# A change to a kernel

A Trainium2 kernel in Tile. Each change is traced through the code before it is run; then its result is given, and at the end why.

## The inputs

From the reference program:

~~~python
kernel_name = 'mk_hybrid_d1_jaxref_r8_817ec0'
~~~

The reference program's inputs, by name, type and shape:

~~~text
L0_attn_a_data: float32 [2, 512, 512]
L0_attn_a_mask: int32 [512, 512]
L0_attn_a_weight: float32 [512, 512]
L0_attn_a_bias: float32 [512]
L0_attn_b_in_proj_w: float32 [18560, 512]
L0_attn_b_conv_w: float32 [10240, 1, 4]
L0_attn_b_conv_b: float32 [10240]
L0_attn_b_dt_bias: float32 [128]
L0_attn_b_A_log: float32 [128]
L0_attn_b_D: float32 [128]
L0_attn_b_norm_w: float32 [8192]
L0_attn_b_out_proj_w: float32 [512, 8192]
L0_ffn_gate_w: int32 [512, 1792]
L0_ffn_gate_z: int32 [4, 1792]
L0_ffn_gate_s: float32 [4, 1792]
L0_ffn_up_w: int32 [512, 1792]
L0_ffn_up_z: int32 [4, 1792]
L0_ffn_up_s: float32 [4, 1792]
L0_ffn_down_w: int32 [1792, 512]
L0_ffn_down_z: int32 [14, 512]
L0_ffn_down_s: float32 [14, 512]
~~~

## The kernel

This version passes the check below. Lines that stand in the diff are not repeated here, as marked.

~~~python
from contextlib import ExitStack
import concourse.bass as bass
import concourse.tile as tile
from concourse import mybir
from concourse.masks import make_identity
from concourse._compat import with_exitstack
F32 = mybir.dt.float32
I32 = mybir.dt.int32
AF = mybir.ActivationFunctionType
ALU = mybir.AluOpType
AX = mybir.AxisListType
P = 128
NTOK = 1024
NT = NTOK // P
SEQ = 512
NCH = SEQ // P
DIM = 512
KC = DIM // P
# ... lines 19 to 25 stand in the diff
FF = 1792
NFC = FF // P
SLAB = 256
NSLAB = FF // SLAB
EPS = 1e-5
PP = 2
@with_exitstack
def kernel_body(
    ctx: ExitStack,
    tc: tile.TileContext,
    x_in: bass.AP,
    mask_t: bass.AP,
    w_t: bass.AP,
    bias: bass.AP,
    win_t: bass.AP,
    conv_w: bass.AP,
    conv_b: bass.AP,
    dt_bias: bass.AP,
    a_log: bass.AP,
    d_skip: bass.AP,
    norm_w: bass.AP,
    wo_t: bass.AP,
    gate_w: bass.AP,
    gate_z: bass.AP,
    gate_s: bass.AP,
    up_w: bass.AP,
    up_z: bass.AP,
    up_s: bass.AP,
    down_w: bass.AP,
    down_z: bass.AP,
    down_s: bass.AP,
    out: bass.AP,
):
    nc = tc.nc
    const = ctx.enter_context(tc.tile_pool(name="const", bufs=1))
    keep = ctx.enter_context(tc.tile_pool(name="keep", bufs=1))
    small = ctx.enter_context(tc.tile_pool(name="small", bufs=4))
    psum = ctx.enter_context(tc.tile_pool(name="psum", bufs=2, space=bass.MemoryType.PSUM))
    x_sb = keep.tile([P, NT, DIM], F32, name="x_sb")
    xn_t = keep.tile([P, KC, NTOK], F32, name="xn_t")
    for t in range(NT):
        nc.sync.dma_start(x_sb[:, t, :], x_in[t * P : (t + 1) * P, :])
    ident = const.tile([P, P], F32, name="ident")
    make_identity(nc, ident)
    ones = const.tile([P, P], F32, name="ones")
    nc.gpsimd.memset(ones, 1.0)
    tri = const.tile([P, P], F32, name="tri")
    nc.gpsimd.memset(tri, 1.0)
# ... lines 74 to 90 stand in the diff
        mv = small.tile([P, 2], F32, name="mv")
# ... lines 92 to 98 stand in the diff
            nc.tensor.transpose(pt[:, kc, :], xn[:, kc * P : (kc + 1) * P], ident)
        nc.scalar.copy(xn_t[:, :, t * P : (t + 1) * P], pt)
    def block_sparse():
        with tc.tile_pool(name="bs", bufs=1) as pool:
            wt = pool.tile([P, KC, DIM], F32, name="wt")
            mk = pool.tile([P, KC, DIM], I32, name="mk")
            bias_b = pool.tile([P, DIM], F32, name="bias_b")
            nc.sync.dma_start(mk, mask_t.rearrange("(kc p) n -> p kc n", p=P))
            nc.sync.dma_start(wt, w_t.rearrange("(kc p) n -> p kc n", p=P))
            nc.sync.dma_start(bias_b, bias.to_broadcast([P, DIM]))
            bd = pool.tile([P, P], F32, name="bd")
            nc.vector.memset(bd, 0.0)
            for i in range(4):
                nc.vector.memset(bd[32 * i : 32 * i + 32, 32 * i : 32 * i + 32], 1.0)
# ... lines 113 to 119 stand in the diff
            wv = wt.rearrange("p kc (b j) -> p (kc b) j", j=32)
            nc.vector.tensor_tensor(wv, wv, on.unsqueeze(2).to_broadcast([P, NB, 32]), ALU.mult)
            for t in range(NT):
# ... lines 123 to 129 stand in the diff
                        lhsT=xn_t[:, kc, t * P : (t + 1) * P],
                        rhs=wt[:, kc, :],
                        start=(kc == 0),
                        stop=(kc == KC - 1),
                    )
                nc.vector.tensor_add(x_sb[:, t, :], x_sb[:, t, :], po)
    def ffn(which, last):
        with tc.tile_pool(name=f"ffn{which}", bufs=1) as pool, tc.tile_pool(
            name=f"ffw{which}", bufs=2
        ) as wp:
            for t in range(NT):
                layernorm(t, pool)
            h_t = pool.tile([P, NFC, NTOK], F32, name="h_t")
            down = pool.tile([P, NFC, DIM], F32, name="down")
            def dequant(dst, w, z, s, shape):
                wi = wp.tile(shape, I32, name="wi", bufs=3)
                zi = wp.tile(shape, I32, name="zi", bufs=3)
                sf = wp.tile(shape, F32, name="sf", bufs=3)
                nc.sync.dma_start(wi, w)
                nc.sync.dma_start(zi, z.partition_broadcast(P))
                nc.sync.dma_start(sf, s.partition_broadcast(P))
                nc.vector.tensor_tensor(dst, wi, zi, ALU.subtract)
                nc.gpsimd.tensor_tensor(dst, dst, sf, ALU.mult)
            for s in range(NSLAB):
                cols = slice(s * SLAB, (s + 1) * SLAB)
                dq = []
                for nm, w, z, sc in (("gq", gate_w, gate_z, gate_s), ("uq", up_w, up_z, up_s)):
                    q = wp.tile([P, KC, SLAB], F32, tag=nm, name=nm)
                    dequant(
                        q,
                        w[:, cols].rearrange("(kc p) i -> p kc i", p=P),
                        z[:, cols],
                        sc[:, cols],
                        [P, KC, SLAB],
                    )
                    dq.append(q)
                gq, uq = dq
                for j in range(SLAB // P):
# ... lines 168 to 175 stand in the diff
                                    ps,
                                    lhsT=q[:, kc, j * P : (j + 1) * P],
                                    rhs=xn_t[:, kc, toks],
                                    start=(kc == 0),
                                    stop=(kc == KC - 1),
                                )
                        sg = wp.tile([P, SEQ], F32, name="sg", bufs=3)
                        nc.scalar.activation(sg, pg, AF.Silu)
                        nc.vector.tensor_mul(h_t[:, fc, toks], sg, pu)
                rows = slice(s * SLAB, (s + 1) * SLAB)
                grps = slice(s * (SLAB // P), (s + 1) * (SLAB // P))
                dequant(
                    down[:, grps, :],
                    down_w[rows, :].rearrange("(j p) n -> p j n", p=P),
                    down_z[grps, :],
                    down_s[grps, :],
# ... lines 192 to 198 stand in the diff
                        lhsT=h_t[:, fc, t * P : (t + 1) * P],
                        rhs=down[:, fc, :],
                        start=(fc == 0),
                        stop=(fc == NFC - 1),
                    )
                nc.vector.tensor_add(x_sb[:, t, :], x_sb[:, t, :], po)
                if last:
                    nc.sync.dma_start(out[t * P : (t + 1) * P, :], x_sb[:, t, :])
# ... lines 207 to 212 stand in the diff
            nw = sc.tile([P, NCT], F32, name="nw")
            nc.sync.dma_start(cw, conv_w.rearrange("p (t k) -> p t k", k=4))
            nc.sync.dma_start(cb, conv_b)
# ... lines 216 to 241 stand in the diff
                            nc.tensor.matmul(
                                pd[:, c, :],
                                lhsT=xn_t[:, kc, t * P : (t + 1) * P],
                                rhs=wdt[:, kc, :],
                                start=(kc == 0),
                                stop=(kc == KC - 1),
                            )
                    nc.vector.tensor_tensor(
                        v[:, b * NCH : (b + 1) * NCH, :],
                        pd,
# ... lines 252 to 297 stand in the diff
                    )
                return ps
            def conv_silu(ps, t, dst):
                a = wrk.tile([P, SEQ], F32, tag="tmp", name="conv", bufs=3)
                nc.scalar.activation(a, ps, AF.Identity, bias=cb[:, t : t + 1], scale=cw[:, t, 3:4])
                for s in range(1, 4):
                    nc.vector.scalar_tensor_tensor(
                        a[:, s:], ps[:, : SEQ - s], cw[:, t, 3 - s : 4 - s], a[:, s:], ALU.mult, ALU.add
# ... lines 306 to 369 stand in the diff
                for c in range(NCH):
# ... lines 371 to 387 stand in the diff
                        pst[:, c].rearrange("p h d -> p (h d)"),
                        lhsT=b_tok[:, c, :],
                        rhs=x_dec[:, c].rearrange("p h d -> p (h d)"),
# ... lines 391 to 397 stand in the diff
                        nc.vector.scalar_tensor_tensor(
                            state[:, c, hh, :],
                            state[:, c - 1, hh, :],
                            e_last[:, b, c - 1, h0 + hh : h0 + hh + 1],
                            pst[:, c, hh, :],
# ... lines 403 to 451 stand in the diff
                        )
                    if ph == 0:
# ... lines 454 to 485 stand in the diff
                    ms[:, t : t + 1],
                    lhsT=sq_acc[:, b, c * P : (c + 1) * P],
                    rhs=ones[:, 0:1],
                    start=True,
                    stop=True,
                )
            rn = small.tile([P, NT], F32, name="rn")
            rsqrt(rn, ms, 1.0 / INTER)
            for t in range(NT):
                nc.vector.scalar_tensor_tensor(
                    x_sb[:, t, :], acc[:, t, :], rn[:, t : t + 1], x_sb[:, t, :], ALU.mult, ALU.add
                )
    block_sparse()
    ffn(0, False)
    mixer()
    ffn(1, True)
def _layout(i):
    import numpy as np
    def c(a):
        return np.ascontiguousarray(a)
    conv = i["L0_attn_b_conv_w"]
    tiles = conv.shape[0] // P
    return [
        ("x", c(i["L0_attn_a_data"]).reshape(NTOK, DIM)),
        ("mask_t", c(i["L0_attn_a_mask"].T)),
        ("w_t", c(i["L0_attn_a_weight"].T)),
        ("bias", c(i["L0_attn_a_bias"]).reshape(1, DIM)),
        ("win_t", c(i["L0_attn_b_in_proj_w"].T)),
        ("conv_w", c(conv.reshape(tiles, P, 4).transpose(1, 0, 2)).reshape(P, tiles * 4)),
        ("conv_b", c(i["L0_attn_b_conv_b"].reshape(tiles, P).T)),
        ("dt_bias", c(i["L0_attn_b_dt_bias"]).reshape(1, H)),
        ("a_log", c(i["L0_attn_b_A_log"]).reshape(1, H)),
        ("d_skip", c(np.repeat(i["L0_attn_b_D"], HD).reshape(NCT, P).T)),
        ("norm_w", c(i["L0_attn_b_norm_w"].reshape(NCT, P).T)),
        ("wo_t", c(i["L0_attn_b_out_proj_w"].T)),
        *[
            (f"{m}_{k}", c(i[f"L0_ffn_{m}_{k}"]))
            for m in ("gate", "up", "down")
            for k in ("w", "z", "s")
        ],
    ]
def kernel(**inputs):
    import numpy as _np
    import concourse.bacc as _bacc
    from concourse.bass_utils import run_bass_kernel_spmd as _run
    nc = _bacc.Bacc("TRN2", target_bir_lowering=False, num_devices=1)
    arrays, args = {}, []
    for name, a in _layout({k: _np.asarray(v) for k, v in inputs.items()}):
        arrays[f"in_{name}_dram"] = a
        args.append(
            nc.dram_tensor(f"in_{name}_dram", a.shape, mybir.dt.from_np(a.dtype), kind="ExternalInput").ap()
        )
    args.append(nc.dram_tensor("out_0_dram", (NTOK, DIM), F32, kind="ExternalOutput").ap())
    with tile.TileContext(nc) as tc:
        kernel_body(tc, *args)
    r = _run(nc, [arrays], core_ids=[0])
    return r.results[0]["out_0_dram"].reshape(2, SEQ, DIM)
~~~

## The check

Each version is built for the chip and then run in the instruction-level simulator with its race detector on. The run must end, and the outputs must be finite and agree with the reference within bounds. A version can fail by a data race, a semaphore race, a deadlock, NaN or inf, wrong values, a read of memory that it has not written, or a refusal by the build. The simulator fills memory that was never written with NaN and refuses most reads of bytes that still belong to an earlier tile. Tile gives a tile its slot at its first write; tiles of one tag take their slots in the order in which the code first writes them, while other ready work may be reordered; a deadlock over slots is found when the kernel is built. The race detector takes semaphore waits and drains, with what follows from them, as order. Queue order serves between TensorE's matmuls and transposes, except in the row-tile case below; on another engine it does not order a compute instruction's write after an earlier compute instruction's read, whatever the distance. It also counts as data races, when nothing orders them, two engines on one PSUM bank and 32-partition quadrant, reads included; two matmuls from different row tiles of one tiling mode into one bank and quadrant; and two Pool instructions in which different Q7 cores both read or both write the same 16 partitions, the cores being counted from each operand's start partition. A wait on an engine's compute instruction covers its earlier compute instructions. Most reads of SBUF or PSUM bytes last written under another tensor's name are refused, padding included.

## Change 1, to the kernel above

~~~diff
--- before.py
+++ after.py
@@ -19,7 +19,6 @@
 H = 128
 HD = 64
 G = 8
-HG = H // G
 INTER = H * HD
 NCT = INTER // P
 CTG = NCT // G
@@ -74,17 +73,12 @@
     nc.gpsimd.affine_select(
         out=tri, in_=tri, compare_op=ALU.is_ge, fill=0.0, base=0, pattern=[[1, P]], channel_multiplier=-1
     )
-    sel = const.tile([HG, HG, P], F32, name="sel")
-    nc.gpsimd.memset(sel, 0.0)
-    nc.gpsimd.affine_select(
-        out=sel, in_=sel, compare_op=ALU.not_equal, fill=1.0, base=0, pattern=[[-1, HG], [0, P]], channel_multiplier=1
-    )
     eps = const.tile([P, 1], F32, name="eps")
     nc.gpsimd.memset(eps, EPS)
     def rsqrt(dst, src, scale):
         nc.scalar.activation(dst, src, AF.Sqrt, bias=eps, scale=scale)
         nc.vector.reciprocal(dst, dst)
-    def layernorm(t, pool):
+    def layernorm(t, pool, tag="xn", bufs=2):
         xt = x_sb[:, t, :]
         stats = small.tile([P, 6], F32, name="stats")
         nc.vector.bn_stats(stats, xt)
@@ -92,7 +86,7 @@
         nc.vector.bn_aggr(mv, stats)
         rstd = small.tile([P, 1], F32, name="rstd")
         rsqrt(rstd, mv[:, 1:2], 1.0)
-        xn = pool.tile([P, DIM], F32, name="xn", bufs=2)
+        xn = pool.tile([P, DIM], F32, tag=tag, name="xn", bufs=bufs)
         nc.vector.tensor_scalar(xn, xt, mv[:, 0:1], rstd, ALU.subtract, ALU.mult)
         pt = psum.tile([P, KC, P], F32, tag="tr", name="ln_tr")
         for kc in range(KC):
@@ -113,7 +107,7 @@
             NB = KC * DIM // 32
             rows = pool.tile([P, NB], F32, name="rows")
             nc.vector.tensor_reduce(rows, mk.rearrange("p kc (b j) -> p (kc b) j", j=32), AX.X, ALU.add)
-            pb = psum.tile([P, NB], F32, tag="bc", name="pb")
+            pb = psum.tile([P, NB], F32, tag="tr", name="pb")
             nc.tensor.matmul(pb, lhsT=bd, rhs=rows, start=True, stop=True)
             on = pool.tile([P, NB], F32, name="on")
             nc.vector.tensor_scalar(on, pb, 0.0, None, ALU.is_gt)
@@ -123,7 +117,7 @@
                 layernorm(t, pool)
             for t in range(NT):
                 nc.gpsimd.tensor_add(x_sb[:, t, :], x_sb[:, t, :], bias_b)
-                po = psum.tile([P, DIM], F32, tag="proj", name="bs_o")
+                po = psum.tile([P, DIM], F32, tag="proj", name="bs_o", bufs=3)
                 for kc in range(KC):
                     nc.tensor.matmul(
                         po,
@@ -168,8 +162,8 @@
                     fc = s * (SLAB // P) + j
                     for half in range(2):
                         toks = slice(half * SEQ, (half + 1) * SEQ)
-                        pg = psum.tile([P, SEQ], F32, tag="proj", name="pg")
-                        pu = psum.tile([P, SEQ], F32, tag="bc", name="pu")
+                        pg = psum.tile([P, SEQ], F32, tag="proj", name="pg", bufs=3)
+                        pu = psum.tile([P, SEQ], F32, tag="tr", name="pu")
                         for ps, q in ((pg, gq), (pu, uq)):
                             for kc in range(KC):
                                 nc.tensor.matmul(
@@ -192,7 +186,7 @@
                     [P, SLAB // P, DIM],
                 )
             for t in range(NT):
-                po = psum.tile([P, DIM], F32, tag="yo", name="ffn_o")
+                po = psum.tile([P, DIM], F32, tag="yo", name="ffn_o", bufs=3)
                 for fc in range(NFC):
                     nc.tensor.matmul(
                         po,
@@ -207,6 +201,7 @@
     def mixer():
         with ExitStack() as st:
             sc = st.enter_context(tc.tile_pool(name="sc", bufs=1))
+            dram = st.enter_context(tc.tile_pool(name="dram", bufs=1, space=bass.MemoryType.DRAM))
             cw = sc.tile([P, (INTER + 2 * G * P) // P, 4], F32, name="cw")
             cb = sc.tile([P, (INTER + 2 * G * P) // P], F32, name="cb")
             dsk = sc.tile([P, NCT], F32, name="dsk")
@@ -216,26 +211,27 @@
             nc.sync.dma_start(dsk, d_skip)
             nc.sync.dma_start(nw, norm_w)
             dt = sc.tile([P, NT, H], F32, name="dt")
-            acs = sc.tile([P, NT, H], F32, name="acs")
+            nacs = sc.tile([P, NT, H], F32, name="nacs")
             dec = sc.tile([P, 2, NCH - 1, H], F32, name="dec")
             e_last = sc.tile([P, 2, NCH - 2, H], F32, name="e_last")
-            adt = sc.tile([P, NT, H], F32, name="adt")
-            with tc.tile_pool(name="dtp", bufs=1) as pool:
-                for t in range(NT):
-                    layernorm(t, pool)
-                wdt = pool.tile([P, KC, H], F32, name="wdt")
+            acs_d = dram.tile([H, NTOK], F32, name="acs_d")
+            acc = sc.tile([P, NT, DIM], F32, name="acc")
+            sq_acc = sc.tile([P, 2, SEQ], F32, name="sq_acc")
+            nc.gpsimd.memset(sq_acc, 0.0)
+            def step_sizes(pool):
+                wdt = pool.tile([P, KC, H], F32, tag="tmp", name="wdt", bufs=3)
                 nc.sync.dma_start(
                     wdt, win_t[:, 2 * INTER + 2 * G * P :].rearrange("(kc p) h -> p kc h", p=P)
                 )
-                dtb = pool.tile([P, H], F32, name="dtb")
+                row = pool.tile([P, 2, H], F32, tag="y", name="row", bufs=2)
+                dtb, aneg = row[:, 0, :], row[:, 1, :]
                 nc.sync.dma_start(dtb, dt_bias.to_broadcast([P, H]))
-                aneg = pool.tile([P, H], F32, name="aneg")
                 nc.sync.dma_start(aneg, a_log.to_broadcast([P, H]))
                 nc.scalar.activation(aneg, aneg, AF.Exp)
                 nc.vector.tensor_scalar(aneg, aneg, -1.0, None, ALU.mult)
-                v = pool.tile([P, NT, H], F32, name="v")
+                v = pool.tile([P, NT, H], F32, tag="bc", name="v", bufs=3)
                 for b in range(2):
-                    pd = psum.tile([P, NCH, H], F32, tag="proj", name="pd")
+                    pd = psum.tile([P, NCH, H], F32, tag="tr", name="pd")
                     for c in range(NCH):
                         t = b * NCH + c
                         for kc in range(KC):
@@ -252,46 +248,63 @@
                         dtb.unsqueeze(1).to_broadcast([P, NCH, H]),
                         ALU.add,
                     )
-                e = pool.tile([P, NT, H], F32, name="e")
-                u = pool.tile([P, NT, H], F32, name="u")
-                r = pool.tile([P, NT, H], F32, name="r")
+                e = pool.tile([P, NT, H], F32, tag="bc", name="e", bufs=3)
+                u = pool.tile([P, NT, H], F32, tag="bc", name="u", bufs=3)
                 nc.scalar.activation(e, v, AF.Abs)
                 nc.scalar.activation(e, e, AF.Exp, scale=-1.0)
                 nc.vector.tensor_scalar(u, e, 1.0, None, ALU.add)
-                nc.vector.scalar_tensor_tensor(r, u, -1.0, e, ALU.add, ALU.subtract)
+                nc.vector.scalar_tensor_tensor(e, u, -1.0, e, ALU.add, ALU.subtract)
                 nc.scalar.activation(dt, u, AF.Ln)
                 nc.vector.reciprocal(u, u)
-                nc.vector.tensor_mul(r, r, u)
-                nc.vector.tensor_sub(dt, dt, r)
+                nc.vector.tensor_mul(e, e, u)
+                nc.vector.tensor_sub(dt, dt, e)
                 nc.vector.scalar_tensor_tensor(dt, v, 0.0, dt, ALU.max, ALU.add)
+                adt = pool.tile([P, NT, H], F32, tag="bc", name="adt", bufs=3)
                 nc.vector.tensor_tensor(
                     adt, dt, aneg.unsqueeze(1).to_broadcast([P, NT, H]), ALU.mult
                 )
+                return adt
+            def decays(pool, adt):
+                for b in range(2):
+                    acs_t = pool.tile([H, SEQ], F32, tag="tmp", name="acs_t", bufs=3)
+                    pt = psum.tile([H, SEQ], F32, tag="tr", name="pacs")
+                    for c in range(NCH):
+                        nc.tensor.matmul(
+                            pt[:, c * P : (c + 1) * P],
+                            lhsT=adt[:, b * NCH + c, :],
+                            rhs=tri,
+                            start=True,
+                            stop=True,
+                        )
+                    nc.vector.tensor_copy(acs_t, pt)
+                    nc.sync.dma_start(acs_d[:, b * SEQ : (b + 1) * SEQ], acs_t)
                 for b in range(2):
                     cs = slice(b * NCH, (b + 1) * NCH)
-                    pa = psum.tile([P, NCH, H], F32, tag="proj", name="pa")
-                    pl = psum.tile([P, NCH, H], F32, tag="bc", name="pl")
+                    pa = psum.tile([P, NCH, H], F32, tag="tr", name="pa")
+                    pl = psum.tile([P, NCH, H], F32, tag="yo", name="pl", bufs=3)
                     nc.tensor.matmul(pa, lhsT=tri, rhs=adt[:, cs, :], start=True, stop=True)
                     nc.tensor.matmul(pl, lhsT=ones, rhs=adt[:, cs, :], start=True, stop=True)
-                    nc.scalar.copy(acs[:, cs, :], pa)
+                    nc.vector.tensor_scalar(nacs[:, cs, :], pa, -1.0, None, ALU.mult)
                     nc.vector.tensor_tensor(
-                        dec[:, b], pl[:, : NCH - 1], acs[:, b * NCH : (b + 1) * NCH - 1, :], ALU.subtract
+                        dec[:, b], pl[:, : NCH - 1], nacs[:, b * NCH : (b + 1) * NCH - 1, :], ALU.add
                     )
                     nc.scalar.activation(dec[:, b], dec[:, b], AF.Exp)
                     nc.scalar.activation(e_last[:, b], pl[:, 1 : NCH - 1], AF.Exp)
-            acc = sc.tile([P, NT, DIM], F32, name="acc")
-            sq_acc = sc.tile([P, 2, SEQ], F32, name="sq_acc")
-            nc.gpsimd.memset(sq_acc, 0.0)
             wts = st.enter_context(tc.tile_pool(name="wts", bufs=2))
             grp = st.enter_context(tc.tile_pool(name="grp", bufs=2))
             act = st.enter_context(tc.tile_pool(name="act", bufs=2))
             wrk = st.enter_context(tc.tile_pool(name="wrk", bufs=2))
-            def project(w, col, b):
-                ps = psum.tile([P, SEQ], F32, tag="proj", name="proj")
+            def load_in(name, ct):
+                w = wts.tile([P, KC, P], F32, tag=name, name=name, bufs=3)
+                col = ct * P
+                nc.sync.dma_start(w, win_t[:, col : col + P].rearrange("(kc p) c -> p kc c", p=P))
+                return w
+            def project(w, b):
+                ps = psum.tile([P, SEQ], F32, tag="proj", name="proj", bufs=3)
                 for kc in range(KC):
                     nc.tensor.matmul(
                         ps,
-                        lhsT=w[:, kc, col : col + P],
+                        lhsT=w[:, kc, :],
                         rhs=xn_t[:, kc, b * SEQ : (b + 1) * SEQ],
                         start=(kc == 0),
                         stop=(kc == KC - 1),
@@ -306,64 +319,55 @@
                     )
                 nc.scalar.activation(dst, a, AF.Silu)
             def group(g):
-                wbc = wts.tile([P, KC, 2, P], F32, name="wbc", bufs=1)
-                src = win_t[:, 2 * INTER : 2 * INTER + 2 * G * P].rearrange(
-                    "(kc p) (j g n) -> p kc j g n", p=P, j=2, g=G
-                )
-                for j in range(2):
-                    nc.sync.dma_start(wbc[:, :, j, :], src[:, :, j, g, :])
+                w = [load_in("wx", 2 * NCT + j * G + g) for j in range(2)]
                 made = []
                 for b in range(2):
-                    b_t = grp.tile([P, SEQ], F32, name="b_t", bufs=1)
+                    b_t = grp.tile([P, SEQ], F32, tag=f"b_t{b}", name="b_t", bufs=1)
                     c_t = grp.tile([P, SEQ], F32, tag=f"c_t{b}", name="c_t")
                     for j, dst in ((0, b_t), (1, c_t)):
-                        conv_silu(project(wbc[:, :, j, :], 0, b), NCT + j * G + g, dst)
+                        conv_silu(project(w[j], b), NCT + j * G + g, dst)
+                    made.append((b_t, c_t))
+                return made
+            def group_scores(made):
+                shared = []
+                for b in range(2):
+                    b_t, c_t = made[b]
                     b_tok = grp.tile([P, NCH - 1, P], F32, tag=f"b_tok{b}", name="b_tok")
                     pt = psum.tile([P, NCH - 1, P], F32, tag="tr", name="b_tr")
                     for c in range(NCH - 1):
                         nc.tensor.transpose(pt[:, c, :], b_t[:, c * P : (c + 1) * P], ident)
                     nc.scalar.copy(b_tok, pt)
                     gm = grp.tile([P, NCH, P], F32, tag=f"gm{b}", name="gm")
-                    pg = psum.tile([P, NCH, P], F32, tag="bc", name="pgm")
+                    pg = psum.tile([P, NCH, P], F32, tag="tr", name="pgm")
                     for c in range(NCH):
                         cc = slice(c * P, (c + 1) * P)
                         nc.tensor.matmul(pg[:, c, :], lhsT=b_t[:, cc], rhs=c_t[:, cc], start=True, stop=True)
                     nc.vector.tensor_tensor(gm, pg, tri.unsqueeze(1).to_broadcast([P, NCH, P]), ALU.mult)
-                    acs_t = grp.tile([HG, SEQ], F32, tag=f"acs_t{b}", name="acs_t")
-                    pa = psum.tile([HG, SEQ], F32, tag="tr", name="pacs")
-                    for c in range(NCH):
-                        nc.tensor.matmul(
-                            pa[:, c * P : (c + 1) * P],
-                            lhsT=adt[:, b * NCH + c, g * HG : (g + 1) * HG],
-                            rhs=tri,
-                            start=True,
-                            stop=True,
-                        )
-                    nc.scalar.copy(acs_t, pa)
-                    made.append((c_t, b_tok, gm, acs_t))
-                return made
-            def load(ph):
+                    shared.append((c_t, b_tok, gm))
+                return shared
+            units = [(j, b) for j in range(PP) for b in range(2)]
+            def load_out(ph):
                 cols = slice(ph * PP * P, (ph + 1) * PP * P)
-                wg = wts.tile([P, KC, PP * P], F32, name="wg")
-                wx = wts.tile([P, KC, PP * P], F32, name="wx")
                 wo = wts.tile([P, PP, DIM], F32, name="wo")
-                nc.sync.dma_start(wx, win_t[:, INTER:][:, cols].rearrange("(kc p) c -> p kc c", p=P))
-                nc.sync.dma_start(wg, win_t[:, cols].rearrange("(kc p) c -> p kc c", p=P))
                 nc.sync.dma_start(wo, wo_t[cols, :].rearrange("(j p) n -> p j n", p=P))
-                return wg, wx, wo
-            def front(ph, wg, wx):
-                made = {}
-                for b in range(2):
-                    for j in range(PP):
-                        k = b * PP + j
-                        xc = act.tile([P, SEQ], F32, tag=f"xc{k}", name="xc")
-                        conv_silu(project(wx, j * P, b), ph * PP + j, xc)
-                        gt = act.tile([P, SEQ], F32, tag=f"gt{k}", name="gt")
-                        nc.scalar.activation(gt, project(wg, j * P, b), AF.Silu)
-                        made[b, j] = xc, gt
-                return made
-            def scan_a(ct, b, xc, shared):
-                c_t, b_tok, gm, acs_t = shared
+                return wo
+            def load_sums(ct, b):
+                h0 = 2 * ct
+                bc = wrk.tile([P, 2, SEQ], F32, name="bc", bufs=3)
+                nc.sync.dma_start(
+                    bc,
+                    acs_d[h0 : h0 + 2, b * SEQ : (b + 1) * SEQ].unsqueeze(0).to_broadcast([P, 2, SEQ]),
+                )
+                return bc
+            def x_front(ct, b, wx):
+                xc = act.tile([P, SEQ], F32, tag=f"xc{ct % PP}{b}", name="xc")
+                conv_silu(project(wx, b), ct, xc)
+                return xc
+            def g_front(ct, b, wg):
+                gt = act.tile([P, SEQ], F32, tag=f"gt{ct % PP}{b}", name="gt")
+                nc.scalar.activation(gt, project(wg, b), AF.Silu)
+                return gt
+            def x_tokens(ct, b, xc):
                 h0 = 2 * ct
                 cs = slice(b * NCH, (b + 1) * NCH)
                 px = psum.tile([P, NCH, 2, HD], F32, tag="tr", name="x_tr")
@@ -371,17 +375,20 @@
                     nc.tensor.transpose(
                         px[:, c].rearrange("p h d -> p (h d)"), xc[:, c * P : (c + 1) * P], ident
                     )
-                x_dt = wrk.tile([P, NCH, 2, HD], F32, name="x_dt")
+                x_dt = wrk.tile([P, NCH, 2, HD], F32, name="x_dt", bufs=4)
                 nc.vector.tensor_tensor(
                     x_dt, px, dt[:, cs, h0 : h0 + 2].unsqueeze(3).to_broadcast([P, NCH, 2, HD]), ALU.mult
                 )
-                x_dec = wrk.tile([P, NCH - 1, 2, HD], F32, name="x_dec")
+                x_dec = wrk.tile([P, NCH - 1, 2, HD], F32, name="x_dec", bufs=2)
                 nc.gpsimd.tensor_tensor(
                     x_dec,
                     x_dt[:, : NCH - 1],
                     dec[:, b, :, h0 : h0 + 2].unsqueeze(3).to_broadcast([P, NCH - 1, 2, HD]),
                     ALU.mult,
                 )
+                return x_dt, x_dec
+            def states(ct, b, x_dec, b_tok):
+                h0 = 2 * ct
                 pst = psum.tile([P, NCH - 1, 2, HD], F32, tag="tr", name="pst")
                 for c in range(NCH - 1):
                     nc.tensor.matmul(
@@ -391,7 +398,7 @@
                         start=True,
                         stop=True,
                     )
-                state = wrk.tile([P, NCH - 1, 2, HD], F32, name="state")
+                state = wrk.tile([P, NCH - 1, 2, HD], F32, name="state", bufs=4)
                 nc.vector.tensor_copy(state[:, 0], pst[:, 0])
                 for c in range(1, NCH - 1):
                     for hh in range(2):
@@ -403,49 +410,60 @@
                             ALU.mult,
                             ALU.add,
                         )
+                return state
+            def scores(ct, b, c_t, gm):
+                bc = load_sums(ct, b)
                 heads = []
                 for hh in range(2):
-                    h = h0 + hh
-                    pbc = psum.tile([P, NCH, P], F32, tag="bc", name="pbc")
-                    nc.tensor.matmul(pbc, lhsT=sel[:, h % HG, :], rhs=acs_t, start=True, stop=True)
-                    m = wrk.tile([P, NCH, P], F32, name="m", bufs=4)
-                    nc.vector.tensor_tensor(
-                        m, pbc, acs[:, cs, h : h + 1].to_broadcast([P, NCH, P]), ALU.subtract
-                    )
-                    nc.vector.tensor_scalar(m, m, 0.0, None, ALU.min)
-                    nc.scalar.activation(m, m, AF.Exp)
-                    ce = wrk.tile([P, NCH - 1, P], F32, name="ce", bufs=4)
-                    nc.scalar.activation(ce, pbc[:, 1:, :], AF.Exp)
-                    nc.vector.tensor_mul(m, m, gm)
+                    h = 2 * ct + hh
+                    m = wrk.tile([P, NCH, P], F32, name="m", bufs=6)
+                    for c in range(NCH):
+                        t = b * NCH + c
+                        nc.scalar.activation(
+                            m[:, c, :], bc[:, hh, c * P : (c + 1) * P], AF.Exp, bias=nacs[:, t, h : h + 1]
+                        )
+                    nc.vector.scalar_tensor_tensor(m, m, 1.0, gm, ALU.min, ALU.mult)
+                    ce = wrk.tile([P, NCH - 1, P], F32, name="ce", bufs=5)
+                    nc.scalar.activation(
+                        ce.rearrange("p c l -> p (c l)"), bc[:, hh, P:], AF.Exp
+                    )
                     nc.gpsimd.tensor_mul(ce, ce, c_t[:, P:].rearrange("p (c l) -> p c l", l=P))
                     heads.append((m, ce))
-                return x_dt, state, heads
-            def scan_b(ct, b, xc, gt, x_dt, state, heads):
-                py = psum.tile([P, SEQ], F32, tag="yo", name="py")
-                for hh, (m, ce) in enumerate(heads):
-                    for c in range(NCH):
-                        dst = py[hh * HD : (hh + 1) * HD, c * P : (c + 1) * P]
+                return heads
+            def scan(ct, b, xc, gt, x_dt, state, heads):
+                py = psum.tile([P, SEQ], F32, tag="yo", name="py", bufs=3)
+                for c in range(NCH):
+                    for hh, (m, ce) in enumerate(heads):
                         nc.tensor.matmul(
-                            dst, lhsT=x_dt[:, c, hh, :], rhs=m[:, c, :], start=True, stop=(c == 0)
+                            py[hh * HD : (hh + 1) * HD, c * P : (c + 1) * P],
+                            lhsT=x_dt[:, c, hh, :],
+                            rhs=m[:, c, :],
+                            start=True,
+                            stop=(c == 0),
                         )
-                        if c:
+                    if c:
+                        for hh, (m, ce) in enumerate(heads):
                             nc.tensor.matmul(
-                                dst, lhsT=state[:, c - 1, hh, :], rhs=ce[:, c - 1, :], start=False, stop=True
+                                py[hh * HD : (hh + 1) * HD, c * P : (c + 1) * P],
+                                lhsT=state[:, c - 1, hh, :],
+                                rhs=ce[:, c - 1, :],
+                                start=False,
+                                stop=True,
                             )
-                y = wrk.tile([P, SEQ], F32, name="y")
+                y = wrk.tile([P, SEQ], F32, tag="y", name="y", bufs=2)
                 nc.vector.scalar_tensor_tensor(y, xc, dsk[:, ct : ct + 1], py, ALU.mult, ALU.add)
                 sq = wrk.tile([P, SEQ], F32, tag="tmp", name="sq", bufs=3)
                 nc.scalar.activation(sq, y, AF.Square)
                 nc.gpsimd.tensor_add(sq_acc[:, b, :], sq_acc[:, b, :], sq)
                 nc.vector.scalar_tensor_tensor(gt, y, nw[:, ct : ct + 1], gt, ALU.mult, ALU.mult)
-            def out_project(ph, b, gts, wo):
-                for c in range(NCH):
-                    t = b * NCH + c
-                    po = psum.tile([P, DIM], F32, tag="yo", name="po")
+            def out_project(ph, ts, gts, wo):
+                for t in ts:
+                    b, c = divmod(t, NCH)
+                    po = psum.tile([P, DIM], F32, tag="yo", name="po", bufs=3)
                     for j in range(PP):
                         nc.tensor.matmul(
                             po,
-                            lhsT=gts[j][:, c * P : (c + 1) * P],
+                            lhsT=gts[j, b][:, c * P : (c + 1) * P],
                             rhs=wo[:, j, :],
                             start=(j == 0),
                             stop=(j == PP - 1),
@@ -454,32 +472,70 @@
                         nc.vector.tensor_copy(acc[:, t, :], po)
                     else:
                         nc.vector.tensor_add(acc[:, t, :], acc[:, t, :], po)
-            def back(ph, made, shared, wo):
-                units = [(b, j) for b in range(2) for j in range(PP)]
-                pend = []
-                def finish(b, j, got):
-                    scan_b(ph * PP + j, b, *made[b, j], *got)
-                    if j == PP - 1:
-                        out_project(ph, b, [made[b, i][1] for i in range(PP)], wo)
-                for b, j in units:
-                    got = scan_a(ph * PP + j, b, made[b, j][0], shared[b])
-                    if pend:
-                        finish(*pend.pop())
-                    pend.append((b, j, got))
-                finish(*pend.pop())
             n_ph = NCT // PP
-            shared = None
-            waiting = None
-            for ph in range(n_ph):
-                wg, wx, wo = load(ph)
-                if ph % (CTG // PP) == 0:
-                    shared = group(ph // (CTG // PP))
-                made = front(ph, wg, wx)
-                if waiting:
-                    back(*waiting)
-                waiting = (ph, made, shared, wo)
-            back(*waiting)
-            ms = psum.tile([P, NT], F32, tag="bc", name="ms")
+            shared = {}
+            xcs, gts = {}, {}
+            with tc.manual_schedule(engines={mybir.EngineType.PE}):
+                for t in range(NT):
+                    layernorm(t, wrk, "tmp", 3)
+                adt = step_sizes(wrk)
+                made = group(0)
+                for j in range(PP):
+                    wx = load_in("wx", NCT + j)
+                    for b in range(2):
+                        xcs[j, b] = x_front(j, b, wx)
+                for j in range(PP):
+                    wg = load_in("wg", j)
+                    for b in range(2):
+                        gts[j, b] = g_front(j, b, wg)
+                shared[0] = group_scores(made)
+                decays(wrk, adt)
+                gts_old = None
+                for ph in range(1, n_ph + 2):
+                    front, back, last = ph < n_ph, ph <= n_ph, ph >= 2
+                    c0, c1 = ph * PP, (ph - 1) * PP
+                    made = None
+                    xcs_new, gts_new, xts, sts, heads = {}, {}, {}, {}, {}
+                    if back:
+                        sh = shared[c1 // CTG]
+                    if front and c0 % CTG == 0:
+                        made = group(c0 // CTG)
+                    for k, (j, b) in enumerate(units):
+                        if back:
+                            xts[j, b] = x_tokens(c1 + j, b, xcs[j, b])
+                            if k < 2:
+                                heads[j, b] = scores(c1 + j, b, sh[b][0], sh[b][2])
+                        if front:
+                            if b == 0:
+                                wx = load_in("wx", NCT + c0 + j)
+                            xcs_new[j, b] = x_front(c0 + j, b, wx)
+                        if back and k:
+                            u = units[k - 1]
+                            sts[u] = states(c1 + u[0], u[1], xts[u][1], sh[u[1]][1])
+                    if last:
+                        wo = load_out(ph - 2)
+                        out_project(ph - 2, range(0, 2), gts_old, wo)
+                    if back:
+                        u = units[-1]
+                        sts[u] = states(c1 + u[0], u[1], xts[u][1], sh[u[1]][1])
+                    if last:
+                        out_project(ph - 2, range(2, NT), gts_old, wo)
+                    if back:
+                        for j, b in units[:2]:
+                            scan(c1 + j, b, xcs[j, b], gts[j, b], xts[j, b][0], sts[j, b], heads[j, b])
+                    if front:
+                        for j in range(PP):
+                            wg = load_in("wg", c0 + j)
+                            for b in range(2):
+                                gts_new[j, b] = g_front(c0 + j, b, wg)
+                        if made:
+                            shared[c0 // CTG] = group_scores(made)
+                    if back:
+                        for j, b in units[2:]:
+                            heads[j, b] = scores(c1 + j, b, sh[b][0], sh[b][2])
+                            scan(c1 + j, b, xcs[j, b], gts[j, b], xts[j, b][0], sts[j, b], heads[j, b])
+                    gts_old, gts, xcs = gts, gts_new, xcs_new
+            ms = psum.tile([P, NT], F32, tag="tr", name="ms")
             for t in range(NT):
                 b, c = divmod(t, NCH)
                 nc.tensor.matmul(
~~~

### Trace

1. The diff in order.
 - Constants: `HG` and `sel` are dropped. `layernorm` takes a tag and a buffer count.
 - PSUM: `pb`, `pu`, `pd`, `pgm`, `pa` and `ms` move to `tr`; `pl` moves to `yo`. `proj` and `yo` get 3 buffers and `bc` leaves PSUM.
 - Mixer setup: `acs` becomes the negated `nacs`, `acs_d` in DRAM is new, and the step-size temporaries move into `wrk` under `tmp`, `y` and `bc`.
 - Weights: `load_in` loads one [P,4,128] tile under `wx` or `wg`, 3 buffers each.
 - `group` is split from `group_scores`, and `scan_a` into `x_tokens`, `states` and `scores`.
 - `scores` reads DRAM sums and clamps after Exp. `scan` interleaves the two heads.
 - The phase loop is rewritten under `manual_schedule` for PE.

2. PSUM space. `tr` uses the pool default of 2; every `proj` tile (`bs_o`, `pg`, `proj`) and every `yo` tile (`ffn_o`, `pl`, `py`, `po`) says 3. The total is 2+3+3 = 8 banks. The widest tiles hold 512 fp32, one bank, so all eight fit.

3. SBUF space in the mixer, bytes per partition.
 - const 1568, keep 32768, small about 512.
 - `sc`: 1280+320+256+256+4096+4096+3072+2048+16384+4096 = 35904.
 - `wts`: 6144+6144+8192 = 20480.
 - `grp`: `b_t` 4096, `c_t` 8192, `b_tok` 6144, `gm` 8192 = 26624.
 - `act`: 8 tags × 2 × 2048 = 32768.
 - `wrk`: tmp 6144, y 4096, bc 12288, x_dt 8192, x_dec 3072, state 6144, m 12288, ce 7680 = 59904.
 - The sum is 210528. The Trainium skill (SBUF page) leaves about 208 KiB usable, so about 2,300 bytes remain. It fits, narrowly.

4. Step sizes. `v`, `e` and `u` take the three `bc` slots. `adt` is the fourth and needs one of the three released. The last read of `v` is `dt, v, 0.0, dt, ALU.max, ALU.add`, written before `adt`'s first write, so its slot comes free too. With r folded into `e`: e = (u−1)−e, then e·(1/u), then dt −= e, the same formula as before. `Ln` reads `u` before the in-place reciprocal, and Tile orders that. `row` holds `dtb` and `aneg` in separate halves, both written by DMA.

5. Sums. `lhsT=adt[:, b*NCH+c, :]` against `tri` gives out[h,l] = Σ_s adt[s,h]·tri[s,l], with tri 1 for l ≥ s. Four column blocks fill one bank, and each start=True clears bits only, while every earlier block is already complete. `acs_t` goes through DVE and then a DMA into `acs_d`; both halves are written in `decays` before the first `load_sums` in phase 1. `acs_d` is a pool tile, so Tile tracks the read after the write. The source view [1,2,512] is broadcast to [P,2,512], matching `bc`. `nacs` = −acs, so `dec` = pl + nacs equals the old pl − acs.

6. Score values. `m` = Exp(bc + nacs) = exp(acs[l] − acs[s]), then min with 1, then times `gm`. For l ≥ s the exponent is at most about 0, so the clamp hardly acts. Can l < s spoil the result? The exponent is positive there and may overflow to +inf. `ALU.min` with 1.0 comes first and yields 1, and `gm` holds 0 there from `tri`; inf × 0 never occurs. The bias comes from a finite sum, so no NaN arises. An intermediate inf remains possible for large A; the input ranges are not printed. The old clamp before Exp and the new one after it agree wherever the mask is nonzero. `ce` exponentiates chunks 1..3, as before.

7. `py` interleaving. For c=1 head 0 writes partitions 0–63 with start=True, then head 1 writes 64–127 with start=True, then both accumulate. Does head 1's start clear head 0's bits in the same bank? The Trainium skill's PSUM page makes the zero region bank × written quadrants: head 0 is quadrants 0–1, head 1 quadrants 2–3. The bits survive. At c=2 a new start clears bits of finished columns, leaving their data. Both use K=128, so there is no second row tile; the column tiles touch different quadrants.

8. PE order against slots, as a fixed order could close a cycle.
 - `x_dec`, 2: unit k needs k−2 released, and `states(k-2)` was issued in trip k−1. Trip 3 needs unit 1, read in trip 2.
 - `x_dt` and `state`, 4: each needs the previous phase's same unit, already scanned.
 - `m`, 6, eight per phase: units 0 and 1 take indices 0–3, unit 2 takes 4–5, unit 3's 6–7 need 0–1, scanned before. Next phase's index 8 needs 2, also scanned.
 - `ce`, 5: index 5 (unit 2, head 1) needs index 0, whose scan precedes it; 6 and 7 need 1 and 2, units 0 and 1, scanned. Index 11 needs 6, scanned in the previous phase.
 - SBUF `bc`, 3: its readers are only ACT, so tiles release without later PE work. `adt` is last read in `decays`, before the first load.

9. Activations. `gt{j}{b}` has 2 buffers: at phase ph, `gts_old` is ph−2 and `gts` is ph−1. `g_front` for ph needs the ph−2 slot, and `out_project(ph-2, range(2, NT), ...)` stands before it. `xc` for ph needs ph−2, scanned one phase earlier. `wx`: at ph=4 `group` takes two slots, the first x load the third, the second x load one of the group's, whose projections are earlier on PE.
 `tmp` tiles before any needed one in code order are read by already issued PE work: `xn` by transposes, `wdt` by `pd`; `conv`, `sq` and `acs_t` have no PE reader.

10. Group data. At ph=4 `group(1)` writes the second `c_t` slots and single-buffer `b_t`, whose old readers were in `group_scores` for group 0. The tail units of ph=4 still use `sh` = shared[0], `c1` = 6; the new `gm` goes to its second slot. At ph=8 the first slots are reused, last read in ph=4. Ph=5 has c1=8 and finds shared[1].

11. Loop ends. n_ph = 32. Ph=1 has `last` false, so `gts_old` None is never used. Ph=32: no front, back on phase 31, out of 30. Ph=33: only `out_project(31)` with the `gts` passed on. `acc` is first copied with argument 0 at ph=2, for all 8 tiles. Each unit is scanned once and `sq_acc` is zeroed before its adds.

12. Operand legality. GpSimd touches only SBUF (`x_dec`, `ce`, `sq_acc`). DVE copies `pacs` from PSUM; the fused `m` operation has SBUF operands only. DMAs touch SBUF and DRAM. No printed use of `sel` or `HG` remains.

13. Weighing. No cycle, race or unwritten read was found. The riskiest new access is the unclamped Exp in `m`, closed by `ALU.min, ALU.mult` before the masked product. Next come the roughly 2,300 spare bytes and the fixed PE order, both traced to a fit. The forecast is a pass, with an overflow on the way as the main doubt.

Verdict before the run: it passes the check (chance of passing: 77 in 100).

### Result

The version produced NaN or inf.

~~~text
NonfiniteError: dt.float32@bc_6361_set+512:[[1024, 128], [1, 128]]_acted has 148 nonfinite elements, 0.9033203125%
~~~

## Trying a fix

The message names tile `bc` at offset 512 in rows of 1024: head `hh` = 1, chunk 0, 128 by 128 elements. Of its activation result, 148 of 16384 elements are nonfinite, the printed 0.9033 percent. Change 1 runs `AF.Exp` with bias `nacs` directly on those sums. The result is exp(acs[l] - acs[s]), and the sums fall along a chunk, so for l < s the exponent is positive. Above about 88.7 it leaves fp32 as inf. Step 6 allowed that intermediate inf, but the check refuses it at the activation, before `ALU.min` can act. A repair must bound the argument at 0 before `AF.Exp`. Masking or clamping later is too late. The other printed exponentials (`e`, `dec`, `e_last`, `ce`) have arguments at or below about 0.

~~~diff
--- before.py
+++ after.py
@@ -418,10 +418,13 @@
                     h = 2 * ct + hh
                     m = wrk.tile([P, NCH, P], F32, name="m", bufs=6)
-                    for c in range(NCH):
-                        t = b * NCH + c
-                        nc.scalar.activation(
-                            m[:, c, :], bc[:, hh, c * P : (c + 1) * P], AF.Exp, bias=nacs[:, t, h : h + 1]
-                        )
-                    nc.vector.scalar_tensor_tensor(m, m, 1.0, gm, ALU.min, ALU.mult)
+                    nc.vector.tensor_tensor(
+                        m,
+                        bc[:, hh, :].rearrange("p (c l) -> p c l", l=P),
+                        nacs[:, b * NCH : (b + 1) * NCH, h : h + 1].to_broadcast([P, NCH, P]),
+                        ALU.add,
+                    )
+                    nc.vector.tensor_scalar(m, m, 0.0, None, ALU.min)
+                    nc.scalar.activation(m, m, AF.Exp)
+                    nc.vector.tensor_mul(m, m, gm)
                     ce = wrk.tile([P, NCH - 1, P], F32, name="ce", bufs=5)
                     nc.scalar.activation(
~~~

The argument is at most 0, so `AF.Exp` yields at most 1 and `gm` still removes l < s. The shapes and in-place forms are those of the old `scan_a`, with `nacs` added instead of `acs` subtracted. No tile or buffer is added, so the roughly 2,300 spare bytes stay. `bc` gains a VectorE reader but no PE reader, so the fixed PE order meets no new slot wait. The run stopped in the scores, so a later fault could still be hidden. Chance of passing: 88 in 100.

The patched version passed the check.

The patched version passed, so bounding before the Exp cures the fault for the check; it was not run on a chip. The patch gives up the bias folded into `AF.Exp` and the fused min and product. "must bound the argument at 0" is too strong: any bound from about 0 up to safely below 88.7, ahead of the Exp, avoids infinity and leaves the kept entries alone. "The other printed exponentials" leaves out `activation(aneg, aneg, AF.Exp)`, whose argument is the input `a_log`, of unprinted sign.

## Why change 1 failed

The rule is the check's, seen in the message: an infinite activation result fails, whatever later instructions make of it. Before the change, `nc.vector.tensor_scalar(m, m, 0.0, None, ALU.min)` stood ahead of the Exp and protected every l < s entry.

By the code's arithmetic min(inf, 1) = 1 and `gm` is 0 there, so a chip's output would likely be unharmed (not run). By the Trainium skill's page on activation tables, inputs at or above a function's high threshold go to its high saturation cubic.

On a chip. Only the checker objects to this; by the code and the pages no harm to the result on a chip follows (not run).

The trace in hindsight. Step 6 reached the place and misjudged it. It wrote "`ALU.min` with 1.0 comes first and yields 1", and "An intermediate inf remains possible", then let the final product decide. The assumption was that only what survives the mask counts, although the failure list names NaN or inf without limiting them to the outputs. Step 13 repeated this by calling the Exp "closed by `ALU.min, ALU.mult`". That line protects the masked product, not the Exp's own output.

The line `tensor_scalar(aneg, aneg, -1.0, None, ALU.mult)` fixes the sign of the decay. Input ranges are not printed, so the exact count could not be derived, but the loss of the guard could.

The space sum of step 3, 210528 bytes with about 2,300 spare, holds, and the patched version adds no tile to it. So do the slot distances in step 8, the phase numbers in steps 10 and 11, and the quadrant argument in step 7. The trace named no second fault, and the passing run showed none.

To carry over. When a clamp is moved from before an Exp to after it, keep the Exp's own output finite on the entries that a mask later discards as well, since this check rejects an infinity in an activation's result even if min and a zero mask would remove it.
